# A change to a kernel

A Trainium2 kernel in raw Bass. Each change is traced through the code before it is run; then its result is given, and at the end why.

## The inputs

From the reference program:

~~~python
kernel_name = 'mk_adj_preln_d1_adj_r2_14d646'
_drawn_inputs = setup_inputs
def setup_inputs(seed: int=0):
    np.random.seed(seed)
    _w = jnp.asarray
    def _rec_inputs():
        import jax
        import jax.numpy as jnp
        _gk = jax.random.key(seed)
        x = -0.0005207 + 1.001 * jax.random.normal(jax.random.fold_in(_gk, 1), (2048, 256), jnp.float32)
        _w = (1.0 + jnp.arange(2048, dtype=jnp.float32)) ** (-0.5)
        _w = _w / _w.mean()
        _pij = jnp.clip(0.00195312 * _w[:, None] * _w[None, :], 0.0, 1.0)
        _a = jax.random.uniform(jax.random.fold_in(_gk, 2), (2048, 2048)) < _pij
        _a = jnp.logical_or(_a, jnp.eye(2048, dtype=bool))
        _af = _a.astype(jnp.float32)
        _af = _af * jax.random.uniform(jax.random.fold_in(_gk, 3), (2048, 2048), jnp.float32, 0.05, 1)
        adj = _af
        return (x, adj)
    x, adj = _rec_inputs()
    def _L0_gnn_setup():
        import jax, jax.numpy as jnp
        import numpy as np
        N, D_IN, D_ATTN, STEPS, P_NUC, TAU = (2048, 256, 64, 2, 0.9, 1.0)
        LN_EPS = 1e-05
        def _xavier(key, shape):
            fan_in, fan_out = (shape[-2], shape[-1])
            lim = np.sqrt(6.0 / (fan_in + fan_out))
            return jax.random.uniform(key, shape, jnp.float32, -lim, lim)
        def _adj_from_feats(Xa, W1, W2, W3):
            Q = Xa @ W1
            K = Xa @ W3
            logits = Q @ W2 @ K.T / TAU
            idx = jnp.argsort(-logits, axis=1)
            vals = jnp.take_along_axis(logits, idx, axis=1)
            csum = jnp.cumsum(jax.nn.softmax(vals, axis=1), axis=1)
            k_i = jnp.sum(csum < P_NUC, axis=1) + 1
            ranks = jnp.arange(logits.shape[1])[None, :]
            keep_sorted = ranks < k_i[:, None]
            inv = jnp.argsort(idx, axis=1)
            keep = jnp.take_along_axis(keep_sorted, inv, axis=1)
            masked = jnp.where(keep, logits, -jnp.inf)
            return jax.nn.softmax(masked, axis=1)
        key = jax.random.key(seed)
        ks = jax.random.split(key, 9)
        return {'X': jax.random.normal(ks[0], (N, D_IN), jnp.float32), 'S': jax.random.uniform(ks[1], (N, N), jnp.float32), 'W1': _xavier(ks[2], (D_IN, D_ATTN)), 'W2': _xavier(ks[3], (D_ATTN, D_ATTN)), 'W3': _xavier(ks[4], (D_IN, D_ATTN)), 'U1': _xavier(ks[5], (STEPS, D_IN, D_IN)), 'U2': _xavier(ks[6], (STEPS, D_IN, D_IN)), 'U3': _xavier(ks[7], (STEPS, D_IN, D_IN)), 'gamma': jnp.ones((D_IN,), jnp.float32), 'beta': jnp.zeros((D_IN,), jnp.float32)}
    _L0_gnn_all = _L0_gnn_setup()
    _L0_gnn_in = {k: v for k, v in _L0_gnn_all.items() if k in ('W1', 'W2', 'W3', 'U1', 'U2', 'U3', 'gamma', 'beta')}
    del _L0_gnn_all
    return {'x': x, 'adj': adj, 'L0_gnn_W1': _L0_gnn_in['W1'], 'L0_gnn_W2': _L0_gnn_in['W2'], 'L0_gnn_W3': _L0_gnn_in['W3'], 'L0_gnn_U1': _L0_gnn_in['U1'], 'L0_gnn_U2': _L0_gnn_in['U2'], 'L0_gnn_U3': _L0_gnn_in['U3'], 'L0_gnn_gamma': _L0_gnn_in['gamma'], 'L0_gnn_beta': _L0_gnn_in['beta']}
def setup_inputs(seed=0):
    import zlib
    import numpy as np
    out = dict(_drawn_inputs(seed))
    spreads = {'L0_gnn_gamma': (1.0, 0.2), 'L0_gnn_beta': (0.0, 0.1)}
    factors = {}
    for name, (base, spread) in spreads.items():
        noise = np.random.default_rng([zlib.crc32(name.encode()), seed]).standard_normal(out[name].shape)
        drawn = base * np.exp(spread * noise) if base else spread * noise
        out[name] = jnp.asarray(drawn.astype(out[name].dtype))
    for name, factor in factors.items():
        out[name] = (out[name] * factor).astype(out[name].dtype)
    return out
~~~

## The kernel

This version passes the check below. Parts that the changes do not touch are left out, as marked.

~~~python
import concourse.bass as bass
from concourse import mybir
from contextlib import ExitStack, contextmanager
F32 = mybir.dt.float32
F32R = mybir.dt.float32r
BF16 = mybir.dt.bfloat16
I32 = mybir.dt.int32
ALU = mybir.AluOpType
ACT = mybir.ActivationFunctionType
AX_X = mybir.AxisListType.X
RMAX = bass.bass_isa.ReduceOp.max
P = 128
N = 2048
D = 256
DA = 64
NT = N // P
STEPS = 2
P_NUC = 0.9
LN_EPS = 1e-5
NK = 4
# ... lines 21 to 26 stand in the diff
AIM = ((4.0, 4.0, 16.0), (0.0, 0.0, 8.0, 20.0))
class Chain:
    def __init__(self, eng, sem, constant):
        self.eng, self.sem, self.constant, self.base, self.n = eng, sem, constant, 0, 0
    def mark(self, ins):
        ins.then_inc(self.sem, 1)
        self.n += 1
    def settle(self):
        self.eng.wait_ge(self.sem, self.base + self.n)
    def step(self, ins):
        self.mark(ins)
        self.settle()
# ... lines 39 to 44 left out
    def step_apart(self, ins):
        self.mark(ins)
        self.settle_apart()
    def enter(self, i, per):
        self.total = self.n
# ... lines 50 to 54 left out
class Drains:
    def __init__(self, eng):
        self.eng = eng
    def mark(self, ins):
        pass
    def settle(self):
        self.eng.drain()
    settle_apart = settle
    def step(self, ins):
        self.eng.drain()
    step_apart = step
BAD = 64
# ... lines 67 to 70 left out
def wait(eng, sem, value):
    if not isinstance(value, int) or value > 0:
        eng.wait_ge(sem, value)
def live(u, lag, first=0):
    return not isinstance(u, int) or 0 <= u - lag < NT
def gnn_kernel(nc, x, adj, w1, w2, w3, u1, u2, u3, gamma, beta, out):
    ctx = ExitStack()
    with ctx:
# ... lines 79 to 90 left out
        def sem(name):
            return ctx.enter_context(nc.semaphore(name))
# ... lines 93 to 96 left out
        hy, _ = sb("hy", [P, NT, D])
        xa, o = sb("xa", [P, NT, D])
        x_in = at("x_in", [P, NT, D], F32, o)
        x_again = at("x_again", [P, NT, D], F32, o)
        st_hi, _ = sb("st_hi", [P, 2, NT // 2, P], F32R)
        st_lo, _ = sb("st_lo", [P, 2, NT // 2, P], F32R)
        s_rows, _ = sb("s_rows", [P, 2, N])
        k_hi, _ = sb("k_hi", [P, N], F32R)
        k_lo, _ = sb("k_lo", [P, N], F32R)
        q_both, _ = sb("q_both", [P, N], F32R)
        q_tile, _ = sb("q_tile", [P, 2, P], F32R)
# ... lines 108 to 118 left out
        pt, o = sb("pt", [P, 2, 4, P])
        xt_pair = at("xt_pair", [P, 2, 2 * D], F32, o)
        w12, o = sb("w12", [P, 2, P])
        w33, _ = sb("w33", [P, 2, P])
        xt = at("xt", [P, 2, P], F32, o)
        u3_last, _ = sb("u3_last", [P, 2, D])
        ident, _ = sb("ident", [P, P])
        xa_tile, o = sb("xa_tile", [P, 2, D])
        q_round = at("q_round", [P, P], F32R, o)
        cand = [sb(f"cand{i}", [P, NSEG, 8])[0] for i in range(3)]
        top, _ = sb("top", [P, NC])
        csum, _ = sb("csum", [P, NC])
        pick, _ = sb("pick", [P, NC])
        tr, _ = sb("tr", [P, NK, 2])
        lo, _ = sb("lo", [P, NK, 2])
        hi, _ = sb("hi", [P, NK, 2])
        full, _ = sb("full", [P, NK, 2])
        gs, _ = sb("gs", [P, NK, 2])
        neg_max, _ = sb("neg_max", [P, NK])
        tail, _ = sb("tail", [P, NK])
        t_star, _ = sb("t_star", [P, NK])
        target, _ = sb("target", [P, NK])
        flag, _ = sb("flag", [P, NK])
        flag_any, _ = sb("flag_any", [P, NK], I32)
        worst32, _ = sb("worst32", [P, 1], I32)
        flags32, _ = sb("flags32", [P, 2, 32])
        cut, _ = sb("cut", [P, NK])
        above, _ = sb("above", [P, NK])
        eight, _ = sb("eight", [P, 8])
        eight_ties, _ = sb("eight_ties", [P, 8])
        p_sum, _ = sb("p_sum", [P, NK, 2])
        p_inv, _ = sb("p_inv", [P, NK])
        sc, _ = sb("sc", [P, 24])
        rowsum, _ = sb("rowsum", [P, NT])
        d_f, _ = sb("d_f", [P, NT])
        d_b, _ = sb("d_b", [P, NT])
        mean, _ = sb("mean", [P, NT])
        rstd, _ = sb("rstd", [P, NT])
        power, _ = sb("power", [P, NT // 2])
        ones, _ = sb("ones", [P, 1])
        assert arena["at"] <= nc.sbuf_usable_end if hasattr(nc, "sbuf_usable_end") and isinstance(nc.sbuf_usable_end, int) else True
        lg = pb("lg", [P, N])
        trp = [pb(f"trp{i}", [P, 512]) for i in range(2)]
        acc = pb("acc", [P, 512])
        ms = pb("ms", [P, 512])
        dve_seq, pool_seq = sem("dve_seq"), sem("pool_seq")
        x_loaded = [sem("x_loaded0"), sem("x_loaded1")]
        w_loaded, u_loaded, gb_loaded = sem("w_loaded"), sem("u_loaded"), sem("gb_loaded")
        x_again_loaded, stored = sem("x_again_loaded"), sem("stored")
        s_loaded = [sem("s_loaded0"), sem("s_loaded1")]
        consts_set = sem("consts_set")
        centered, squared, var_set, rstd_set = sem("centered"), sem("squared"), sem("var_set"), sem("rstd_set")
        normed, h_set = sem("normed"), sem("h_set")
        w1t_made, w1t_copied, w12_made, w12_copied = sem("w1t_made"), sem("w1t_copied"), sem("w12_made"), sem("w12_copied")
        staged, staged_t, xt_copied, projected, proj_read = (sem("staged"), sem("staged_t"), sem("xt_copied"),
                                                             sem("projected"), sem("proj_read"))
# ... lines 175 to 183 stand in the diff
        st_full, hi_done, lo_done, st_used, acc_read = (sem("st_full"), sem("hi_done"), sem("lo_done"),
                                                        sem("st_used"), sem("acc_read"))
        post_t, post_xt, post_z, z_read = sem("post_t"), sem("post_xt"), sem("post_z"), sem("z_read")
        block = ctx.enter_context(nc.Block())
        def wait_apart(eng, sem, value):
            if not isinstance(value, int):
                value = eng.compute_val(value)
                eng.wait_ge(consts_set, 1)
            wait(eng, sem, value)
# ... lines 193 to 205 left out
        def _(sp):
# ... lines 207 to 213 left out
            sp.dma_start(u3_last[:, :, :], u3[1].rearrange("(k p) d -> p k d", p=P)).then_inc(w_loaded, 16)
            def load_s(g, row, b, sums_read):
                transposed = 4 * (g - 1)
                if not isinstance(transposed, int):
                    transposed = sp.compute_val(transposed)
                wait(sp, st_full, transposed)
                if sums_read is not None:
                    sp.wait_ge(row_done, sums_read)
                    sp.wait_ge(col_done, sums_read)
                sp.dma_start(s_rows[:, b, :], adj[bass.ds(row * P, P), :]).then_inc(s_loaded[b], 16)
            for b in range(2):
                load_s(b, b, b, None)
            with every(sp, 2, NT, 2) as t:
                for b in range(2):
# ... lines 228 to 240 stand in the diff
            for c in range(2):
                sp.wait_ge(y_final, c + 1)
                sp.dma_start(out[c * N // 2:(c + 1) * N // 2, :].rearrange("(t p) d -> p t d", p=P),
                             hy[:, 8 * c:8 * c + 8, :]).then_inc(stored, 16)
            sp.wait_ge(stored, 32)
        @block.gpsimd
        def _(pool):
            seq = Chain(pool, pool_seq, consts_set)
            seq.mark(pool.memset(ident[:, :], 0.0))
# ... lines 250 to 266 left out
            def stage_tile(ph, t, b):
# ... lines 268 to 272 left out
                pool.tensor_copy(stage[:, b, 0:D], src[:, bass.ds(t, 1), :].rearrange("p a d -> p (a d)")).then_inc(staged, 1)
            def slot(s, u, k):
                g = NT * s + u
                if live(u, 0):
                    wait_apart(pool, lg_full, g - 1)
                    pool.tensor_copy(q_tile[:, k % 2, :], q_both[:, bass.ds(u * P, P)]).then_inc(q_copied, 1)
                    wait_apart(pool, s_loaded[k % 2], 8 * (g - k % 2) + 16)
                    diag = s_rows[:, k % 2, bass.ds(u * P, P)]
                    pool.tensor_tensor(diag, diag, ident[:, :], ALU.add).then_inc(diag_done, 1)
                    if s == 0:
# ... lines 283 to 298 stand in the diff
                with every(pool, 2, NT, 2) as t:
                    for b in range(2):
                        stage_tile(s, t + b, b)
                pool.wait_ge(proj_read, NT * (s + 1))
# ... lines 303 to 306 left out
        def _(pe):
            pe.wait_ge(consts_set, 1)
            pe.wait_ge(w_loaded, 80)
            for b in range(2):
                last = nc.tensor.transpose(ms[0:DA, b * P:(b + 1) * P], w1_in[:, b, :], ident[:, :])
            last.then_inc(w1t_made, 1)
            pe.wait_ge(w1t_copied, 1)
            for b in range(2):
                last = nc.tensor.matmul(acc[:, b * DA:(b + 1) * DA], w1_t[:, b, :], w2_in[:, :], start=True, stop=True)
# ... lines 316 to 318 left out
            def transposes(ph, t, b):
# ... lines 320 to 322 left out
                for j in range(4 if ph else 2):
                    last = nc.tensor.transpose(trp[b][:, j * P:(j + 1) * P], stage[:, b, j * P:(j + 1) * P], ident[:, :])
                last.then_inc(staged_t, 1)
            def project(ph, t, b):
# ... lines 327 to 331 left out
                for c, w in ((0, w12), (1, w33)):
                    for j in range(2):
                        last = nc.tensor.matmul(proj[b][:, c * P:(c + 1) * P], w[:, j, :], xt_pair[:, b, j * P:(j + 1) * P],
                                                start=(j == 0), stop=(j == 1))
                if ph:
# ... lines 337 to 339 left out
                    for m in range(2):
                        for j in range(2):
                            last = nc.tensor.matmul(lg[:, (2 * b + m) * 512:(2 * b + m + 1) * 512],
# ... lines 343 to 358 left out
            def logits(g, k):
                pe.wait_ge(q_copied, g + 1)
                wait(pe, exp_done, g)
                for c in range(4):
                    cols = slice(512 * c, 512 * c + 512)
                    nc.tensor.matmul(lg[:, cols], q_tile[:, k % 2, :], k_hi[:, cols], start=True, stop=False)
                    last = nc.tensor.matmul(lg[:, cols], q_tile[:, k % 2, :], k_lo[:, cols], start=False, stop=True)
                last.then_inc(lg_full, 1)
            def s_transposes(g, k, j):
                if j >= 2:
                    pe.wait_ge(lo_done, 4 * g + j - 1)
                else:
                    wait(pe, lo_done, 4 * g)
                for b in range(4):
                    cols = slice((4 * j + b) * P, (4 * j + b + 1) * P)
                    last = nc.tensor.transpose(trp[j % 2][:, b * P:(b + 1) * P], s_rows[:, k % 2, cols], ident[:, :])
                last.then_inc(st_full, 1)
            def s_products(s, g, half):
# ... lines 377 to 379 left out
                for b in range(NT // 2):
                    j = half * NT // 2 + b
                    first, end = j == 0, j == NT - 1
                    if s == 0:
                        nc.tensor.matmul(acc[:, :], st_hi[:, half, b, :], h_split[:, j, :], start=first, stop=False)
                        last = nc.tensor.matmul(acc[:, 0:D], st_lo[:, half, b, :], h_split[:, j, 0:D], start=False, stop=end)
                    else:
                        nc.tensor.matmul(acc[:, :], st_hi[:, half, b, :], v_split[:, j, 0:512], start=first, stop=False)
                        nc.tensor.matmul(acc[:, :], st_hi[:, half, b, :], v_split[:, j, 512:1024], start=False, stop=False)
                        last = nc.tensor.matmul(acc[:, :], st_lo[:, half, b, :], v_split[:, j, 0:512], start=False, stop=end)
                last.then_inc(st_used, 1)
            def p_transposes(g, k, j):
                wait(pe, pt_copied, 4 * g + j - 1)
                for b in range(4):
                    cols = slice((4 * j + b) * P, (4 * j + b + 1) * P)
                    last = nc.tensor.transpose(trp[j % 2][:, b * P:(b + 1) * P], e[:, k, cols], ident[:, :])
                last.then_inc(pt_full, 1)
            def ax_products(s, g, j):
                pe.wait_ge(pt_copied, 4 * g + j + 1)
                rhs = xa if s else hy
                for b in range(4):
                    i = 4 * j + b
                    last = nc.tensor.matmul(ms[:, 0:D], pt[:, j % 2, b, :], rhs[:, i, :], start=(i == 0), stop=(i == NT - 1))
# ... lines 403 to 453 stand in the diff
                    pe.wait_ge(scales_set, 1)
                    pe.wait_ge(u_loaded, 80)
                phase(s)
                pe.wait_ge(proj_read, NT * (s + 1))
                if s:
                    pe.wait_ge(v_done, NT)
                else:
                    pe.wait_ge(h_lo_set, 2)
# ... lines 462 to 467 stand in the diff
                wait(act, var_set, n)
                nc.scalar.activation(squares[:, :, :], src[:, 8 * c:8 * c + 8, :], ACT.Square).then_inc(squared, 1)
            norm_squares(0, x_in)
            norm_squares(1, x_in)
            for c in range(2):
                rows = slice(8 * c, 8 * c + 8)
                act.wait_ge(normed, c + 1)
                nc.scalar.activation(hy[:, rows, :], x_in[:, rows, :], ACT.Relu).then_inc(h_set, 1)
                act.wait_ge(h_set, c + 1)
                nc.scalar.copy(h_split[:, rows, 0:D], hy[:, rows, :]).then_inc(h_hi_copied, 1)
            act.wait_ge(w1t_made, 1)
            nc.scalar.copy(w1_t[:, :, :], ms[0:DA, 0:2 * P]).then_inc(w1t_copied, 1)
            act.wait_ge(w12_made, 1)
            for c in range(2):
                last = nc.scalar.copy(w12[:, :, c * DA:(c + 1) * DA], acc[:, 0:2 * DA].rearrange("p (b a) -> p b a", b=2))
            last.then_inc(w12_copied, 1)
            def copy_xt(ph, t, b):
# ... lines 485 to 488 left out
                nc.scalar.copy(xt_pair[:, b, 0:w], trp[b][:, 0:w]).then_inc(xt_copied, 1)
            def scale_v(t, b):
                act.wait_ge(projected, NT + t + 1)
                wait(act, v_done, t)
                m = (2 * b + 1) * 512
                nc.scalar.mul(v_tmp[:, 0:D], lg[:, m:m + D], d_f[:, bass.ds(t, 1)])
                nc.scalar.mul(v_tmp[:, D:2 * D], lg[:, m + D:m + 2 * D], d_b[:, bass.ds(t, 1)]).then_inc(v_scaled, 1)
                act.wait_ge(v_scaled, t + 1)
                nc.scalar.copy(v_split[:, bass.ds(t, 1), 0:2 * D].rearrange("p a d -> p (a d)"), v_tmp[:, :]).then_inc(v_hi_set, 1)
            def copy_hi(g, k, j):
                act.wait_ge(st_full, 4 * g + j + 1)
                if j % 2 == 0:
# ... lines 501 to 561 stand in the diff
                        copy_xt(s, t + 1 + b, 1 - b)
                        if s:
                            scale_v(t + b, b)
                copy_xt(s, NT - 1, 1)
                if s:
                    scale_v(NT - 2, 0)
                    scale_v(NT - 1, 1)
                run_slots(act, slot, None, None, s)
            norm_squares(2, hy)
# ... lines 571 to 576 stand in the diff
                return sc[:, i:i + 1]
            def normalize(n, src):
                c = n % 2
                rows = slice(8 * c, 8 * c + 8)
                view, m, r = src[:, rows, :], mean[:, rows], rstd[:, rows]
                seq.step(V.tensor_reduce(m, view, AX_X, ALU.add))
                seq.step(V.tensor_scalar(m, m, 1.0 / D, None, ALU.mult))
                V.tensor_tensor(view, view, m.unsqueeze(2).to_broadcast([P, NT // 2, D]),
                                ALU.subtract).then_inc(centered, 1)
                dve.wait_ge(squared, n + 1)
                seq.step(V.tensor_reduce(r, squares[:, :, :], AX_X, ALU.add))
                V.tensor_scalar(r, r, 1.0 / D, LN_EPS, ALU.mult, ALU.add).then_inc(var_set, 1)
# ... lines 589 to 598 left out
            def read_projection(ph, t, b):
# ... lines 600 to 602 left out
                q, kk = proj_bank[b][:, 0:P], proj_bank[b][:, P:2 * P]
# ... lines 604 to 608 left out
                last = V.tensor_tensor(k_lo[:, cols], kk, k_hi[:, cols].bitcast(F32), ALU.subtract)
                if ph:
# ... lines 611 to 616 left out
                    last = V.scalar_tensor_tensor(y, lg[:, m + D:m + 2 * D], d_b[:, dt], y, ALU.mult, ALU.add)
# ... lines 618 to 629 left out
            def masked_halves(k, threshold, op, sums):
                for h in range(2):
                    part = e[:, k, h * N // 2:(h + 1) * N // 2]
                    yield h, V.scalar_tensor_tensor(win[:, :], part, threshold, part, op, ALU.mult,
                                                    accum_out=sc[:, sums + h:sums + h + 1])
            def next_guess(k, aim, first, seq=seq):
                t, r, big_r = tr[:, k, 0:1], tr[:, k, 1:2], tail[:, k:k + 1]
                pair, lo2, hi2 = tr[:, k, :], lo[:, k, :], hi[:, k, :]
                seq.mark(V.tensor_scalar(col(1), r, big_r, None, ALU.is_le))
                seq.mark(V.tensor_scalar(col(2), r, big_r, 8192.0, ALU.is_le, ALU.mult))
                seq.mark(V.tensor_scalar(col(3), t, aim, big_r, ALU.mult, ALU.add))
                seq.settle()
                if first:
                    seq.mark(V.tensor_scalar(lo2, pair, col(1), None, ALU.mult))
                else:
                    seq.mark(V.scalar_tensor_tensor(lo2, pair, col(1), lo2, ALU.mult, ALU.max))
                seq.mark(V.scalar_tensor_tensor(hi2, pair, col(2), full[:, k, :] if first else hi2, ALU.add, ALU.min))
                seq.settle()
                seq.mark(V.tensor_tensor(sc[:, 4:6], hi2, lo2, ALU.subtract))
                seq.mark(V.tensor_scalar(col(6), col(3), hi[:, k, 1:2], lo[:, k, 1:2], ALU.min, ALU.subtract))
                seq.settle()
# ... lines 651 to 658 stand in the diff
                for h, ins in masked_halves(k, tr[:, k, 0:1], ALU.is_lt, 10):
                    seq.step_apart(ins)
                    for i in range(NSEG // 2):
                        last = V.max(cand[0][:, h * NSEG // 2 + i, :], win[:, i * P:(i + 1) * P])
                    seq.step(last)
                seq.mark(V.tensor_scalar(col(12), col(10), col(11), -1.0, ALU.add, ALU.mult))
                seq.mark(V.tensor_scalar(target[:, k:k + 1], full[:, k, 1:2], P_NUC, None, ALU.mult))
                seq.mark(V.tensor_reduce(col(14), cand[0][:, :, 7:8].rearrange("p s a -> p (s a)"), AX_X, ALU.max))
                seq.settle_apart()
                src = 0
                for r in range(ROUNDS):
                    eight = top[:, 8 * r:8 * r + 8]
                    seq.mark(V.max(eight, cand[src][:, :, :].rearrange("p s c -> p (s c)")))
                    if r == 0:
                        seq.mark(V.tensor_scalar(above[:, k:k + 1], col(12), full[:, k, 1:2], None, ALU.add))
                    seq.settle_apart()
                    if r < ROUNDS - 1:
                        dst = 1 if src != 1 else 2
                        seq.step_apart(V.match_replace(cand[dst][:, :, :].rearrange("p s c -> p (s c)"), eight,
                                                 cand[src][:, :, :].rearrange("p s c -> p (s c)"), 0.0))
                        src = dst
                goal, best = target[:, k:k + 1], t_star[:, k:k + 1]
                seq.step(V.tensor_tensor_scan(csum[:, :], top[:, :], top[:, :], above[:, k:k + 1], ALU.add, ALU.max))
                seq.step(V.tensor_scalar(pick[:, :], csum[:, :], goal, None, ALU.is_lt, ALU.add, accum_out=col(15)))
                seq.step(V.scalar_tensor_tensor(pick[:, :], csum[:, :], goal, top[:, :], ALU.is_ge, ALU.mult))
                seq.step(V.tensor_reduce(best, pick[:, :], AX_X, ALU.max))
                seq.step(V.tensor_scalar(pick[:, :], top[:, :], best, None, ALU.is_ge, ALU.add, accum_out=col(16)))
                seq.mark(V.tensor_scalar(cut[:, k:k + 1], col(16), col(15), None, ALU.subtract))
                seq.step(V.tensor_scalar(col(17), above[:, k:k + 1], goal, None, ALU.is_ge))
                seq.step(V.tensor_scalar(col(18), col(16), NC - 0.5, col(17), ALU.is_gt, ALU.add))
                seq.mark(V.tensor_scalar(col(20), cut[:, k:k + 1], 1.5, None, ALU.is_gt))
                seq.step(V.tensor_scalar(col(19), col(14), best, col(18), ALU.is_ge, ALU.add))
                seq.step(V.tensor_scalar(col(17), cut[:, k:k + 1], 9.5, col(20), ALU.is_gt, ALU.add))
                return V.tensor_scalar(flag[:, k:k + 1], col(19), float(BAD), col(17), ALU.mult, ALU.add)
            def drained(ins):
                V.drain()
# ... lines 695 to 706 left out
            def mask_by_index(k):
# ... lines 708 to 713 left out
                for h in range(2):
                    part = e[:, k, h * N // 2:(h + 1) * N // 2]
                    drained(V.tensor_scalar(win[:, :], part, best, best, ALU.is_equal, ALU.mult))
                    drained(V.tensor_tensor_scan(win[:, :], win[:, :], win[:, :], col(14), ALU.add, ALU.max))
                    drained(V.tensor_copy(col(14), win[:, N // 2 - 1:N // 2]))
                    drained(V.tensor_scalar(win[:, :], win[:, :], col(13), 1e-30, ALU.is_ge, ALU.mult))
                    drained(V.scalar_tensor_tensor(win[:, :], part, best, win[:, :], ALU.subtract, ALU.is_ge))
                    drained(V.scalar_tensor_tensor(part, part, 1.0, win[:, :], ALU.mult, ALU.mult,
                                                   accum_out=col(15 + h)))
                return V.tensor_scalar(p_sum[:, k, 0:1], col(15), col(16), None, ALU.add)
            def cut_ties(k, done=0):
                drained(V.tensor_scalar(col(21), cut[:, k:k + 1], 1.0 + done, None, ALU.subtract))
                drained(V.tensor_scalar(eight_ties[:, :], eight[:, :], col(21), t_star[:, k:k + 1], ALU.is_lt, ALU.mult))
                row = e[:, k, ::-1]
                drained(V.match_replace(row, eight_ties[:, :], row, 0.0))
# ... lines 729 to 755 stand in the diff
                        for r in range(ROUNDS):
                            cut_ties(k, 8 * r)
                        keep(k).then_inc(dve_seq, 1)
                with dve.Else():
                    with dve.If(worst >= 1):
                        cut_ties(k)
                        with dve.If(worst >= 2):
                            for r in range(1, ROUNDS):
                                cut_ties(k, 8 * r)
                    seq.mark(keep(k))
                seq.settle()
                V.reciprocal(p_inv[:, k:k + 1], p_sum[:, k, 0:1]).then_inc(p_ready, 1)
# ... lines 768 to 797 stand in the diff
                    dve.wait_ge(st_used, 2 * g + 2)
                    if s == 0:
                        row = y1[:, bass.ds(u, 1), :].rearrange("p a d -> p (a d)")
                        seq.step(V.tensor_copy(row, acc[:, 0:D]))
                        V.tensor_tensor(row, acc[:, D:2 * D], row, ALU.add).then_inc(acc_read, 1)
                    else:
                        y = hy[:, bass.ds(u, 1), :].rearrange("p a d -> p (a d)")
# ... lines 805 to 818 stand in the diff
                if s:
                    dve.wait_ge(colsum_made, 1)
                    dve.wait_ge(row_done, NT)
                    seq.mark(V.tensor_scalar(d_b[:, :], acc[:, 0:NT], 1e-12, None, ALU.max))
                    seq.mark(V.tensor_scalar(d_f[:, :], rowsum[:, :], 1e-12, None, ALU.max))
                    seq.settle()
                    seq.mark(V.reciprocal(d_b[:, :], d_b[:, :]))
                    V.reciprocal(d_f[:, :], d_f[:, :]).then_inc(scales_set, 1)
                    dve.wait_ge(scales_set, 1)
                with every(dve, 0, NT, 2) as t:
                    seq.enter(t, PROJ_PER_TILE[s])
                    for b in range(2):
# ... lines 831 to 837 stand in the diff
                seq.step(normalize(2 + c, hy))
                if c == 0:
                    dve.wait_ge(gb_loaded, 32)
                    dve.wait_ge(x_again_loaded, 16)
                seq.step(V.tensor_tensor(view, view, gb[:, 0:1, :].to_broadcast([P, NT // 2, D]), ALU.mult))
                seq.step(V.tensor_tensor(view, view, gb[:, 1:2, :].to_broadcast([P, NT // 2, D]), ALU.add))
                V.tensor_tensor(view, view, x_again[:, rows, :], ALU.add).then_inc(y_final, 1)
# ... lines 845 to 863 left out
~~~

## The check

Each version is built for the chip and then run in the instruction-level simulator with its race detector on. The run must end, and the outputs must be finite and agree with the reference within bounds. A version can fail by a data race, a semaphore race, a deadlock, NaN or inf, wrong values, a read of memory that it has not written, or a refusal by the build. The simulator fills memory that was never written with NaN and refuses most reads of bytes that still belong to an earlier tile.

## Change 1, to the kernel above

~~~diff
--- before.py
+++ after.py
@@ -21,6 +21,8 @@
 NSEG = 16
 ROUNDS = 5
 NC = 8 * ROUNDS
+AIM_AGAIN = 20.0
+RETRIES = 3
 SLACK = 1 / 16
 BISECT = 44
 FIRST_GUESS = (1 / 400, 1 / 1000)
@@ -175,9 +177,11 @@
         v_scaled, v_hi_set, v_done = sem("v_scaled"), sem("v_hi_set"), sem("v_done")
         colsum_made, scales_set = sem("colsum_made"), sem("scales_set")
         diag_done, col_done, row_done = sem("diag_done"), sem("col_done"), sem("row_done")
-        h_hi_copied, h_lo_set, y_final, relu_done = sem("h_hi_copied"), sem("h_lo_set"), sem("y_final"), sem("relu_done")
+        h_hi_copied, h_lo_set, y_final = sem("h_hi_copied"), sem("h_lo_set"), sem("y_final")
         q_copied, lg_full, max_done, exp_done = sem("q_copied"), sem("lg_full"), sem("max_done"), sem("exp_done")
-        guess_set, mass_done = sem("guess_set"), sem("mass_done")
+        guess_set = [sem(f"guess_set{i}") for i in range(3)]
+        relu_done = [sem(f"relu_done{i}") for i in range(3)]
+        mass_done = [sem(f"mass_done{i}") for i in range(3)]
         flag_set, flag_reduced = sem("flag_set"), sem("flag_reduced")
         p_ready, pt_full, pt_copied, ax_done, xa_done = (sem("p_ready"), sem("pt_full"), sem("pt_copied"),
                                                          sem("ax_done"), sem("xa_done"))
@@ -228,13 +232,13 @@
                     load_s(t + b, t + b, b, sp.compute_val(t + b - 1))
             for b in range(2):
                 load_s(NT + b, b, b, NT - 1 + b)
-            sp.wait_ge(xa_done, NT)
+            sp.wait_ge(xa_done, NT + 1)
             for m, src in enumerate((u1[0], u2[0], u1[1], u2[1], u3[0])):
                 sp.dma_start(u_mats[:, :, m * D:(m + 1) * D], src.rearrange("(k p) d -> p k d", p=P)).then_inc(u_loaded, 16)
             with every(sp, 2, NT, 2) as t:
                 for b in range(2):
                     load_s(t + b + NT, t + b, b, None)
-            sp.wait_ge(xa_done, 2 * NT)
+            sp.wait_ge(xa_done, 2 * NT + 1)
             sp.dma_start(gb[:, 0, :], gamma.partition_broadcast(P)).then_inc(gb_loaded, 16)
             sp.dma_start(gb[:, 1, :], beta.partition_broadcast(P)).then_inc(gb_loaded, 16)
             sp.dma_start(x_again[:, :, :], x.rearrange("(t p) d -> p t d", p=P)).then_inc(x_again_loaded, 16)
@@ -283,16 +287,16 @@
                         wait_apart(pool, diag_done, g + 1)
                         wait_apart(pool, col_done, g)
                         pool.tensor_tensor(colacc[:, :], colacc[:, :], s_rows[:, k % 2, :], ALU.add).then_inc(col_done, 1)
-                if live(u, 2):
-                    kk = (k - 2) % NK
-                    wait_apart(pool, flag_set, g - 1)
+                if live(u, 3):
+                    kk = (k - 3) % NK
+                    wait_apart(pool, flag_set, g - 2)
                     pool.partition_all_reduce(flag_any[:, kk:kk + 1], flag[:, kk:kk + 1], P, RMAX).then_inc(flag_reduced, 1)
             for s in range(STEPS):
                 if s == 0:
                     pool.wait_ge(h_set, 2)
                     pool.wait_ge(w12_made, 1)
                 else:
-                    pool.wait_ge(xa_done, NT)
+                    pool.wait_ge(xa_done, NT + 1)
                     pool.wait_ge(acc_read, NT)
                 for b in range(2):
                     stage_tile(s, b, b)
@@ -403,51 +407,50 @@
                 last.then_inc(ax_done, 1)
             def slot(s, u, k):
                 g = NT * s + u
+                a, k3 = g - 4, (k - 3) % NK
+                if live(u, 0):
+                    logits(g, k)
+                if live(u, 4):
+                    pe.wait_ge(xa_done, a + 1)
+                    for j in range(3):
+                        ax_products(s, a, j)
+                        if j < 2:
+                            p_transposes(a, k, j + 2)
                 if live(u, 0):
                     pe.wait_ge(diag_done, g + 1)
-                    logits(g, k)
-                    wait(pe, pt_copied, 4 * (g - 3) if not isinstance(u, int) or u > 3 else 4 * NT * s)
-                    s_transposes(g, k, 0)
-                    s_transposes(g, k, 1)
+                    for j in range(2):
+                        wait(pe, pt_copied, 4 * a + 3 + j if not isinstance(u, int) or u > 3 else 4 * NT * s)
+                        s_transposes(g, k, j)
+                if live(u, 4):
+                    ax_products(s, a, 3)
+                if live(u, 0):
+                    s_transposes(g, k, 2)
+                    s_transposes(g, k, 3)
                 if s and live(u, 4):
                     n = u - 4
-                    pe.wait_ge(xa_done, NT + n + 1)
+                    pe.wait_ge(xa_done, a + 2)
+                    pe.wait_ge(z_read, n + 1)
                     for j in range(2):
                         last = nc.tensor.transpose(ms[:, D + j * P:D + (j + 1) * P], xa_tile[:, k % 2, j * P:(j + 1) * P], ident[:, :])
                     last.then_inc(post_t, 1)
                 if live(u, 0):
-                    s_transposes(g, k, 2)
-                    s_transposes(g, k, 3)
                     s_products(s, g, 0)
                 if s and live(u, 4):
-                    n = u - 4
                     pe.wait_ge(post_xt, n + 1)
                     for j in range(2):
-                        last = nc.tensor.matmul(ms[:, 0:D], xt[:, j, :], u3_last[:, j, :], start=(j == 0), stop=(j == 1))
+                        last = nc.tensor.matmul(ms[:, D:2 * D], xt[:, j, :], u3_last[:, j, :], start=(j == 0), stop=(j == 1))
                     last.then_inc(post_z, 1)
                 if live(u, 0):
                     s_products(s, g, 1)
                 if live(u, 3):
-                    a = g - 3
-                    kk = (k - 3) % NK
-                    pe.wait_ge(p_ready, a + 1)
-                    if live(u, 0):
-                        pe.wait_ge(lo_done, 4 * g + 4)
-                    else:
-                        pe.wait_ge(lo_done, 4 * NT * (s + 1))
-                    p_transposes(a, kk, 0)
-                    p_transposes(a, kk, 1)
-                    wait(pe, xa_done, a)
-                    if s and live(u, 4):
-                        pe.wait_ge(z_read, u - 3)
-                    for j in range(4):
-                        ax_products(s, a, j)
-                        if j < 2:
-                            p_transposes(a, kk, j + 2)
+                    pe.wait_ge(p_ready, g - 2)
+                    for j in range(2):
+                        pe.wait_ge(lo_done, 4 * g + 3 + j if live(u, 0) else 4 * NT * (s + 1))
+                        p_transposes(g - 3, k3, j)
             for s in range(STEPS):
                 if s:
                     pe.wait_ge(col_done, NT)
-                    pe.wait_ge(xa_done, NT)
+                    pe.wait_ge(xa_done, NT + 1)
                     for j in range(NT):
                         last = nc.tensor.matmul(acc[:, j:j + 1], colacc[:, j * P:(j + 1) * P], ones[:, :], start=True, stop=True)
                     last.then_inc(colsum_made, 1)
@@ -462,6 +465,7 @@
                 run_slots(pe, slot, None, None, s)
         @block.scalar
         def _(act):
+            act.drain().then_inc(xa_done, 1)
             def norm_squares(n, src):
                 c = n % 2
                 act.wait_ge(centered, n + 1)
@@ -501,61 +505,72 @@
                     wait(act, st_used, 2 * g - 1 + j // 2)
                 b = 4 * (j % 2)
                 nc.scalar.copy(st_hi[:, j // 2, b:b + 4, :], trp[j % 2][:, :]).then_inc(hi_done, 1)
-            def tail_mass(index, k, free):
-                act.wait_ge(guess_set, index)
-                wait(act, mass_done, index - 1)
-                if free is not None:
-                    act.wait_ge(*free)
+            def relu_sum(i, n, k):
+                act.wait_ge(guess_set[i], n + 1)
                 nc.scalar.activation(junk[:, :], e[:, k, :], ACT.Relu, bias=tr[:, k, 0:1], scale=-1.0,
-                                     accum_out=gs[:, k, 0:1]).then_inc(relu_done, 1)
-                act.wait_ge(relu_done, index)
+                                     accum_out=gs[:, k, 0:1]).then_inc(relu_done[i], 1)
+            def sign_sum(i, n, k):
+                act.wait_ge(relu_done[i], n + 1)
                 nc.scalar.activation(junk[:, :], e[:, k, :], ACT.Sign, bias=tr[:, k, 0:1], scale=-1.0,
-                                     accum_out=gs[:, k, 1:2]).then_inc(mass_done, 1)
+                                     accum_out=gs[:, k, 1:2]).then_inc(mass_done[i], 1)
+            def copy_pt(a, j):
+                act.wait_ge(pt_full, 4 * a + j + 1)
+                wait(act, ax_done, 4 * a + j - 1)
+                nc.scalar.copy(pt[:, j % 2, :, :], trp[j % 2][:, :]).then_inc(pt_copied, 1)
             def slot(s, u, k):
                 g = NT * s + u
+                k1 = (k - 1) % NK
                 if live(u, 0):
                     copy_hi(g, k, 0)
                     copy_hi(g, k, 1)
+                if live(u, 4):
+                    act.wait_ge(ax_done, 4 * (g - 4) + 4)
+                    if s == 0:
+                        dst = xa[:, bass.ds(u - 4, 1), :].rearrange("p a d -> p (a d)")
+                    else:
+                        dst = xa_tile[:, k % 2, :]
+                    nc.scalar.mul(dst, ms[:, 0:D], p_inv[:, k:k + 1]).then_inc(xa_done, 1)
                 if live(u, 1):
-                    tail_mass(3 * g - 1, (k - 1) % NK, None)
-                if s and live(u, 4):
-                    act.wait_ge(post_t, u - 3)
-                    wait(act, post_z, u - 4)
-                    nc.scalar.copy(xt[:, :, :], ms[:, D:2 * D]).then_inc(post_xt, 1)
-                if live(u, 0):
-                    copy_hi(g, k, 2)
-                    copy_hi(g, k, 3)
+                    wait(act, mass_done[2], g - 1)
+                    relu_sum(1, g - 1, k1)
+                    sign_sum(1, g - 1, k1)
+                if live(u, 0):
                     act.wait_ge(max_done, g + 1)
                     wait(act, pt_full, 4 * (g - 3))
                     nc.scalar.activation(e[:, k, :], lg[:, :], ACT.Exp, bias=neg_max[:, k:k + 1],
                                          accum_out=full[:, k, 1:2]).then_inc(exp_done, 1)
-                if live(u, 1):
-                    tail_mass(3 * g, (k - 1) % NK, None)
-                if live(u, 0):
+                    copy_hi(g, k, 2)
+                    copy_hi(g, k, 3)
+                if s and live(u, 4):
+                    act.wait_ge(post_t, u - 3)
+                    nc.scalar.copy(xt[:, :, :], ms[:, D:2 * D]).then_inc(post_xt, 1)
+                if live(u, 0):
+                    wait(act, mass_done[1], g)
+                    if s:
+                        act.wait_ge(v_done, NT)
+                    relu_sum(0, g, k)
+                    sign_sum(0, g, k)
+                    act.wait_ge(mass_done[0], g + 1)
                     if s == 0:
-                        act.wait_ge(diag_done, g + 1)
-                        wait(act, mass_done, 3 * g)
                         nc.scalar.activation(junk[:, :], s_rows[:, k % 2, :], ACT.Copy,
                                              accum_out=rowsum[:, bass.ds(u, 1)]).then_inc(row_done, 1)
-                    tail_mass(3 * g + 1, k, (v_done, NT) if s else (row_done, g + 1))
+                        act.wait_ge(row_done, g + 1)
                 if live(u, 3):
-                    a = g - 3
-                    kk = (k - 3) % NK
-                    for j in range(4):
-                        act.wait_ge(pt_full, 4 * a + j + 1)
-                        wait(act, ax_done, 4 * a + j - 1)
-                        nc.scalar.copy(pt[:, j % 2, :, :], trp[j % 2][:, :]).then_inc(pt_copied, 1)
-                    act.wait_ge(ax_done, 4 * a + 4)
-                    if s == 0:
-                        dst = xa[:, bass.ds(u - 3, 1), :].rearrange("p a d -> p (a d)")
-                    else:
-                        wait(act, post_t, u - 4)
-                        dst = xa_tile[:, kk % 2, :]
-                    nc.scalar.mul(dst, ms[:, 0:D], p_inv[:, kk:kk + 1]).then_inc(xa_done, 1)
+                    copy_pt(g - 3, 0)
+                    copy_pt(g - 3, 1)
+                if live(u, 1):
+                    if not live(u, 0):
+                        act.wait_ge(mass_done[1], g)
+                    relu_sum(2, g - 1, k1)
+                if live(u, 3):
+                    copy_pt(g - 3, 2)
+                    copy_pt(g - 3, 3)
+                if live(u, 1):
+                    sign_sum(2, g - 1, k1)
             for s in range(STEPS):
                 if s:
                     act.wait_ge(scales_set, 1)
-                    act.wait_ge(mass_done, 3 * NT)
+                    act.wait_ge(mass_done[2], NT)
                 copy_xt(s, 0, 0)
                 with every(act, 0, NT - 2, 2) as t:
                     for b in range(2):
@@ -571,6 +586,7 @@
             norm_squares(3, hy)
         @block.vector
         def _(dve):
+            dve.drain().then_inc(z_read, 1)
             seq = Chain(dve, dve_seq, consts_set)
             V = nc.vector
             def col(i):
@@ -651,8 +667,8 @@
                 seq.step(V.reciprocal(col(7), col(5)))
                 seq.step(V.tensor_scalar(col(8), col(6), col(7), col(4), ALU.mult, ALU.mult))
                 return V.tensor_scalar(t, col(8), lo[:, k, 0:1], None, ALU.add)
-            def mass_from_sums(g, index, k):
-                dve.wait_ge(mass_done, index)
+            def mass_from_sums(i, n, k):
+                dve.wait_ge(mass_done[i], n + 1)
                 seq.step(V.tensor_scalar(col(0), gs[:, k, 1:2], 0.5, N / 2 - SLACK, ALU.mult, ALU.add))
                 seq.step(V.tensor_scalar(tr[:, k, 1:2], col(0), tr[:, k, 0:1], gs[:, k, 0:1], ALU.mult, ALU.subtract))
             def search_window(k, seq=seq):
@@ -729,27 +745,38 @@
             def keep(k):
                 return V.scalar_tensor_tensor(e[:, k, :], e[:, k, :], t_star[:, k:k + 1], e[:, k, :],
                                               ALU.is_ge, ALU.mult, accum_out=p_sum[:, k, 0:1])
-            def search_again(k):
-                drains = Drains(dve)
-                drained(V.tensor_scalar(tr[:, k, 1:2], full[:, k, 1:2], above[:, k:k + 1], None, ALU.subtract))
-                next_guess(k, AIM[1][-1], False, drains)
-                dve.drain()
-                search_window(k, drains)
-                dve.drain()
+            def gather_flags(k):
                 drained(V.memset(flags32[:, 0, :], 0.0))
                 drained(V.tensor_copy(flags32[:, 0, 0:1], flag[:, k:k + 1]))
                 drained(V.transpose(flags32[:, 1, :], flags32[:, 0, :]))
                 drained(V.tensor_reduce(worst32[:, :], flags32[:, 1, :], AX_X, ALU.max))
-                worst = V.value_load(worst32[0:1, :], min_val=0, max_val=5 * BAD)
+            def flags_total():
+                total = V.value_load(worst32[0:1, :], min_val=0, max_val=5 * BAD)
                 for i in range(1, 4):
-                    worst = worst + V.value_load(worst32[32 * i:32 * i + 1, :], min_val=0, max_val=5 * BAD)
-                return worst
+                    total = total + V.value_load(worst32[32 * i:32 * i + 1, :], min_val=0, max_val=5 * BAD)
+                return total
+            def search_again(k):
+                drains = Drains(dve)
+                t = tr[:, k, 0:1]
+                drained(V.tensor_scalar(tr[:, k, 1:2], full[:, k, 1:2], above[:, k:k + 1], None, ALU.subtract))
+                drained(V.tensor_scalar(col(22), flag[:, k:k + 1], float(BAD), None, ALU.is_ge))
+                drained(V.tensor_copy(col(21), t))
+                drained(next_guess(k, AIM_AGAIN, False, drains))
+                drained(V.tensor_scalar(col(23), t, col(21), col(22), ALU.subtract, ALU.mult))
+                drained(V.tensor_scalar(t, col(23), col(21), None, ALU.add))
+                drained(search_window(k, drains))
+                gather_flags(k)
             def mask(a, k):
                 wait_apart(dve, flag_reduced, a + 1)
                 worst = V.value_load(flag_any[0:1, k:k + 1], min_val=0, max_val=5 * BAD)
                 with dve.If(worst >= BAD):
-                    again = search_again(k)
-                    with dve.If(again >= BAD):
+                    gather_flags(k)
+                    with dve.Fori(0, RETRIES) as _:
+                        again = flags_total()
+                        with dve.If(again >= BAD):
+                            search_again(k)
+                    unproven = flags_total()
+                    with dve.If(unproven >= BAD):
                         bisect(k)
                         mask_by_index(k).then_inc(dve_seq, 1)
                     with dve.Else():
@@ -768,30 +795,22 @@
             def slot(s, u, k):
                 g = NT * s + u
                 k1, k2, k3 = (k - 1) % NK, (k - 2) % NK, (k - 3) % NK
-                if live(u, 0):
+                if live(u, 3):
+                    mask(g - 3, k3)
+                if live(u, 0):
+                    dve.wait_ge(lg_full, g + 1)
+                    V.tensor_reduce(neg_max[:, k:k + 1], lg[:, :], AX_X, ALU.max, negate=True).then_inc(max_done, 1)
                     split_lo(g, 0)
                     split_lo(g, 1)
+                    dve.wait_ge(exp_done, g + 1)
+                    seq.mark(V.tensor_scalar(tail[:, k:k + 1], full[:, k, 1:2], 1 - P_NUC, None, ALU.mult))
+                    V.tensor_scalar(tr[:, k, 0:1], full[:, k, 1:2], FIRST_GUESS[s], 0.5, ALU.mult, ALU.min).then_inc(guess_set[0], 1)
                 if live(u, 1):
-                    mass_from_sums(g - 1, 3 * g - 1, k1)
-                    next_guess(k1, AIM[s][1], False).then_inc(guess_set, 1)
-                if live(u, 3):
-                    mask(g - 3, k3)
-                if live(u, 0):
-                    dve.wait_ge(lg_full, g + 1)
-                    V.tensor_reduce(neg_max[:, k:k + 1], lg[:, :], AX_X, ALU.max, negate=True).then_inc(max_done, 1)
+                    mass_from_sums(1, g - 1, k1)
+                    next_guess(k1, AIM[s][1], False).then_inc(guess_set[2], 1)
+                if live(u, 0):
                     split_lo(g, 2)
                     split_lo(g, 3)
-                    dve.wait_ge(exp_done, g + 1)
-                    seq.mark(V.tensor_scalar(tail[:, k:k + 1], full[:, k, 1:2], 1 - P_NUC, None, ALU.mult))
-                    V.tensor_scalar(tr[:, k, 0:1], full[:, k, 1:2], FIRST_GUESS[s], 0.5, ALU.mult, ALU.min).then_inc(guess_set, 1)
-                if live(u, 1):
-                    mass_from_sums(g - 1, 3 * g, k1)
-                    seq.step(next_guess(k1, AIM[s][2], False))
-                    if s:
-                        for _, ins in masked_halves(k1, tr[:, k1, 0:1], ALU.is_lt, 10):
-                            seq.step(ins)
-                        seq.step(V.tensor_scalar(tr[:, k1, 1:2], col(10), col(11), None, ALU.add))
-                        seq.step(next_guess(k1, AIM[s][3], False))
                 if live(u, 2):
                     search_window(k2).then_inc(flag_set, 1)
                 if live(u, 0):
@@ -805,14 +824,21 @@
                         du = bass.ds(u, 1)
                         seq.step(V.scalar_tensor_tensor(y, acc[:, 0:D], d_f[:, du], y, ALU.mult, ALU.add))
                         V.scalar_tensor_tensor(y, acc[:, D:2 * D], d_b[:, du], y, ALU.mult, ALU.add).then_inc(acc_read, 1)
+                    mass_from_sums(0, g, k)
+                    next_guess(k, AIM[s][0], True).then_inc(guess_set[1], 1)
                 if s and live(u, 4):
                     dve.wait_ge(post_z, u - 3)
                     dve.wait_ge(acc_read, g - 3)
                     y = hy[:, bass.ds(u - 4, 1), :].rearrange("p a d -> p (a d)")
-                    V.tensor_tensor(y, ms[:, 0:D], y, ALU.add).then_inc(z_read, 1)
-                if live(u, 0):
-                    mass_from_sums(g, 3 * g + 1, k)
-                    next_guess(k, AIM[s][0], True).then_inc(guess_set, 1)
+                    V.tensor_tensor(y, ms[:, D:2 * D], y, ALU.add).then_inc(z_read, 1)
+                if live(u, 1):
+                    mass_from_sums(2, g - 1, k1)
+                    seq.step(next_guess(k1, AIM[s][2], False))
+                    if s:
+                        for _, ins in masked_halves(k1, tr[:, k1, 0:1], ALU.is_lt, 10):
+                            seq.step(ins)
+                        seq.step(V.tensor_scalar(tr[:, k1, 1:2], col(10), col(11), None, ALU.add))
+                        seq.step(next_guess(k1, AIM[s][3], False))
             proj_bank = [acc, ms]
             per = DVE_PER_SLOT
             for s in range(STEPS):
@@ -831,7 +857,7 @@
                         read_projection(s, t + b, b)
                     seq.leave(NT, PROJ_PER_TILE[s], 2)
                 run_slots(dve, slot, seq, per, s)
-            dve.wait_ge(z_read, NT)
+            dve.wait_ge(z_read, NT + 1)
             for c in range(2):
                 rows = slice(8 * c, 8 * c + 8)
                 view = hy[:, rows, :]
~~~

### Trace

1. Hunks in order.
- Constants `AIM_AGAIN`, `RETRIES`.
- `guess_set`, `relu_done`, `mass_done` become three semaphores each.
- SP: waits on `xa_done` rise by 1.
- Pool: the flag reduce moves to lag 3; `xa_done` wait rises by 1.
- PE slot: AX products move to lag 4; post product moves from `ms[:, 0:D]` to `ms[:, D:2 * D]`; per-bank waits on `trp`; `diag_done` wait moves after `logits`.
- ACT: initial `xa_done` increment; `tail_mass` split into `relu_sum` and `sign_sum`; `copy_pt`; the waits on `diag_done`, `post_z` and, before the `xa_tile` write, `post_t` are removed.
- DVE: initial `z_read` increment; retry loop in `mask`; slot reordered; final `z_read` wait rises by 1.

2. Lags. Tile a now finishes in slot a+4: ACT's `xa` write is under `live(u, 4)`. The post transposes already ran at lag 4 for s=1, but for s=0 nothing ran at lag 4 before. `run_slots` is left out, so the slot count for s=0 cannot be read here. `DVE_PER_SLOT` is also left out; comparing `seq` marks per slot, the old slot has mask, tail mark, three `mass_from_sums`, three or four `next_guess`, the search and the accumulator step, and the new slot has the same set reordered. The count per slot is unchanged.

3. Is the flag chain free of cycles? DVE slot g opens with `mask(g - 3)`, needing `flag_reduced >= g-2`. Pool gives increment number g-2 in slot g at lag 3, after `flag_set >= g-2`. DVE's `search_window(k2)` in slot g-1 handles tile g-3 and is increment g-2. But Pool first runs its lag-0 part of slot g: `lg_full >= g-1`, `s_loaded`, `col_done`. The load of S tile g needs `st_full >= 4(g-1)` and `row_done >= g-1`, both from slot g-2. No dependence on DVE slot g, so the reduce is reachable.

4. PE slot g-1 ends with `pe.wait_ge(p_ready, g - 2)` written for its own index: in slot G it waits `p_ready >= G-2`, tile G-3, given by `mask(G-3)` at the head of DVE slot G. That needs Pool slot G, which needs `lg_full >= G-1`, and the end of DVE slot G-1, whose `mass_done[2]` wait rests on P transposes and AX products that stand earlier in PE slot G than this wait. Reachable.

5. ACT and PE in slot g=5. PE: `logits(5)` needs `exp_done >= 5` (ACT slot 4). Then `xa_done >= 2` (a=1): initial 1 plus tile 0, written in ACT slot 4. `ax_products(1, 0)` needs `pt_copied >= 5`; ACT slot 4 copies tile 1, j=0..3, giving 5..8. `p_transposes(1, k, 2)` needs `pt_copied >= 5`, and `copy_pt(1, 2)` needs `pt_full >= 7` and `ax_done >= 5`, both given early in PE slot 5 while ACT is still in slot 4. `relu_sum(2, 3)` before it needs `guess_set[2] >= 4` from DVE slot 4, which needs `mass_done[1] >= 4` from earlier in ACT slot 4. No cycle. `e[:, k]` with k=1 is tile 1's buffer, since (5-4) mod 4 = 1; Exp of tile 5 into it waits `pt_full >= 4*(5-3) = 8`, all four transposes of tile 1.

6. `trp` banks. `s_transposes(5, k, 0)` waits `pt_copied >= 4+3 = 7` (j=2 copy out of `trp[0]`), j=1 waits 8. P transposes at slot end wait `lo_done >= 4g+3+j`. `split_lo` is left out; the counts match one increment per j. At u=4 in s=0, a=0 gives 3 and 4, the right copies.

7. Bank `ms` is one 512-column fp32 tile, one PSUM bank. The Trainium skill, "PSUM — Partial Sum Buffer", says two engines in one bank and quadrant collide even at different columns, so every pair needs an order. Take s=1, u=5, g=21, a=17, n=1.
- PE slot 21 starts by writing `ms[:, 0:D]` in `ax_products(1, 17, 0)`, after `logits(21)` and `pe.wait_ge(xa_done, 18)`.
- DVE slot 20 reads `ms[:, D:2 * D]` for n=0: `V.tensor_tensor(y, ms[:, D:2 * D], y, ALU.add).then_inc(z_read, 1)`, after `post_z >= 1`.
- The old code had `pe.wait_ge(z_read, u - 3)` ahead of `ax_products`. The new `z_read` wait stands only before the post transposes, after all four `ax_products`.

8. Does another wait order DVE's read before that PE write? PE's waits: `q_copied >= 22` (Pool, after `lg_full >= 20`); `exp_done >= 21` (ACT slot 20, after `max_done >= 21`, early DVE slot 20); `xa_done >= 18` (early ACT slot 20); end of PE slot 20: `p_ready >= 18` (head of DVE slot 20), `lo_done >= 84` (`split_lo(20, 3)`, before the search). `ax_products(17, 0)` needs `pt_copied >= 69`, `copy_pt(17, 0)` in ACT slot 20. Before it ACT runs `relu_sum(0, 20)`, needing `guess_set[0] >= 21`, early DVE slot 20. All of these DVE points come before `search_window`, the `acc` reads, `mass_from_sums(0, ...)` and then the `ms` read. `copy_pt(17, 2)` follows `relu_sum(2, 19)`, needing `guess_set[2] >= 20`, also early in DVE slot 20. The matmuls j=0..2 need `pt_copied` up to 71 only. Nothing orders the DVE read of `ms` against them. The bytes differ (columns 256..511 against 0..255) but the bank is the same.

9. How likely is overlap? DVE reaches the read after `post_z`, `st_used >= 42` and `mass_done[0] >= 21`. PE starts slot 21 right after `s_products(1, 20, 1)` and two P transposes, then needs `copy_pt(17, 0)`, which follows `mass_done[0] >= 21` on ACT. DVE, released by the same `mass_done[0]`, runs `next_guess` and then reads `ms`. The two fall close in time, and no semaphore relates them on any schedule.

10. Other `ms` pairs. Post transposes into `ms[:, D:]` wait `xa_done >= a+2` (ACT's read of `ms[:, 0:D]` done) and `z_read >= n+1` (initial 1 plus n reads). The post product waits `post_xt >= n+1`. ACT's copy into `xt` lost its `post_z` wait; `post_t >= n+1` follows `z_read >= n+1`, which follows `post_z >= n`, so `xt` is free. DVE's read against ACT's `ms[:, 0:D]` read in slot 21: ACT waits `ax_done >= 72`, which again has no link to `z_read`: a second unordered pair on the bank, read against read.

11. Removed ACT waits. The row sum lost `diag_done`; `copy_hi(g, k, 0)` waits `st_full >= 4g+1`, after PE's `diag_done >= g+1`, so it is covered. `junk` writes: `relu_sum(1)` after `mass_done[2] >= g-1`, `relu_sum(0)` after `mass_done[1] >= g`, `relu_sum(2)` after `mass_done[0]` and `row_done`. `xa_tile[:, k % 2]` reuse lost `post_t`; `ax_done` of a later PE slot follows those transposes in PE order.

12. Retry loop. `gather_flags` writes `worst32` with drains before `flags_total`; columns 21..23 fit `sc` of 24. `drained`'s body is `V.drain()`. The branch runs only when a flag reaches `BAD`.

13. Weighing. Counts and cycles close for s=0. The one fault found is the missing order between DVE's read of `ms[:, D:2 * D]` and PE's next AX writes into the same bank, first met at s=1, u=4 to 5. No bytes overlap, so it fails only as a bank conflict; if the detector went by bytes the version could pass. The forecast is a PSUM bank race.

Verdict before the run: it fails with a data race (chance of passing: 30 in 100).

### Result

The version failed with a data race.

~~~text
PsumBankConflict: PSUM bank conflict (core 0): DVE READ(ms) and the earlier PE WRITE(ms) both use PSUM bank 7, partitions 0-31, and nothing orders them: the earlier instruction is PE instruction #2180 and engine DVE is only synchronized with PE instructions through #2144.
Prior Instruction I-2432 :  PE Matmult out=[dt.float32@ms_set:[[512, 128], [1, 256]]] in=[dt.float32@xa_54_set+2816:[[4096, 128], [1, 256]], dt.float32@pt_75_set+384:[[1024, 128], [1, 128]]] start_tensor_calc=False stop_tensor_calc=False tile_size=(128, 128) tile_position=(0, 0)  update:S[ax_done]++1
Current Instruction I-10393 : DVE TensorTensor out=[dt.float32@hy_53_set:R[DVE_tmp_10398][[4096, 128], [1, 256]]] in=[dt.float32@ms_set+256:[[512, 128], [1, 256]], dt.float32@hy_53_set:R[DVE_tmp_10398][[4096, 128], [1, 256]]] op=AluOpType.add  update:S[z_read]++1
~~~

## Trying a fix

Steps 7 to 9 found this pair. The message's PE matmult reads `xa` at +2816, block 11, so it is `ax_products` j=2; DVE's `ms` +256 read is unordered with it in bank 7, known only through #2144. The `z_read` wait must precede `ax_products`.

~~~diff
--- before.py
+++ after.py
@@ -413,4 +413,6 @@
                 if live(u, 4):
                     pe.wait_ge(xa_done, a + 1)
+                    if s:
+                        pe.wait_ge(z_read, u - 3)
                     for j in range(3):
                         ax_products(s, a, j)
@@ -430,5 +432,4 @@
                     n = u - 4
                     pe.wait_ge(xa_done, a + 2)
-                    pe.wait_ge(z_read, n + 1)
                     for j in range(2):
                         last = nc.tensor.transpose(ms[:, D + j * P:D + (j + 1) * P], xa_tile[:, k % 2, j * P:(j + 1) * P], ident[:, :])
~~~

With the initial increment, `z_read >= u - 3` means every earlier post read is done, so PE's AX writes follow DVE's read. ACT's scaling read follows `ax_done`, which closes step 10's read pair too. The awaited read needs only slot g-1 work from PE and ACT, so no cycle appears. The remaining risk is a fault later in the second step, in the last slots or the retry path, that this stop hid. Chance of passing: 84 in 100.

The patched version passed the check.

The run passed, and the code shows a cure: every AX write now follows the earlier post reads. By the code it also orders step 10's pair, which no run reported by itself; nothing was run on a chip. The patch gives up the overlap of a slot's four `ax_products` calls, and of the `trp` transposes among them, with DVE's work up to its post read in the slot before. The wait could also stand ahead of `logits`.

## Why change 1 failed

The deciding rule is in the Trainium skill, "PSUM — Partial Sum Buffer": two engines must be ordered per bank and quadrant, even on disjoint columns. Before the change, the `z_read` wait stood after the post product and ahead of the AX matmuls of the same slot, so these followed DVE's read of that slot. On a chip (not run), an overlap would raise a collision error and likely corrupt the read, by that page.

The trace in hindsight. Steps 7 and 8 decided it: they found the `z_read` wait displaced behind `ax_products` and showed that PE's other waits reach only DVE points before the read. The values 18, 21, 22, 69, 71, 84 and step 10's 72 recount correctly.

The result settles step 13's doubt: the detector goes by bank, not bytes. The message does not name the slot, so "u=4 to 5" stays likely. Step 13 counts one fault, though step 10 had found a second unordered pair; that pair was not reported, but the code supports it, and the patched version orders it. Steps 2, 6 and 8 rested on left-out lines: `run_slots`, `DVE_PER_SLOT`, `split_lo`.

To carry over. When a reschedule moves a result to other columns of the same PSUM bank and moves the wait with it, check that every access of another engine to that bank and quadrant, in the next slot too, is still ordered before or after each access to the result. Between two engines, disjoint columns in one bank and quadrant need the same order as shared bytes.
